# A change to a kernel

A Trainium2 kernel in raw Bass. Each change is traced through the code before it is run; then its result is given, and at the end why.

## The inputs

From the reference program:

~~~python
kernel_name = 'mk_flamingo_gated_d4_seqx_r8_9f570c'
~~~

The reference program's inputs, by name, type and shape:

~~~text
x: float32 [4, 512, 128]
ctx_1024: float32 [4, 154, 128]
mask_BxS2_bf1: bool [4, 154]
g_xattn: float32 [4]
g_ffn: float32 [4]
L0_xattn_Wq: float32 [128, 128]
L0_xattn_Wk: float32 [128, 128]
L0_xattn_Wv: float32 [128, 128]
L0_xattn_Wo: float32 [128, 128]
L0_xattn_q_norm_w: float32 [8]
L0_xattn_k_norm_w: float32 [8]
L0_ffn_gate_w: float32 [128, 8]
L0_ffn_gate_b: float32 [8]
L0_ffn_w1: float32 [8, 128, 512]
L0_ffn_b1: float32 [8, 512]
L0_ffn_w2: float32 [8, 512, 128]
L0_ffn_b2: float32 [8, 128]
L1_xattn_Wq: float32 [128, 1024]
L1_xattn_bq: float32 [1024]
L1_xattn_Wk: float32 [128, 1024]
L1_xattn_bk: float32 [1024]
L1_xattn_Wv: float32 [128, 1024]
L1_xattn_bv: float32 [1024]
L1_xattn_Wo: float32 [1024, 128]
L1_xattn_bo: float32 [128]
L1_xattn_ln_gamma: float32 [128]
L1_xattn_ln_beta: float32 [128]
L1_ffn_gate_w: float32 [128, 8]
L1_ffn_gate_up_w: float32 [8, 128, 512]
L1_ffn_down_w: float32 [8, 256, 128]
L2_xattn_Wq: float32 [128, 128]
L2_xattn_bq: float32 [128]
L2_xattn_Wk: float32 [128, 128]
L2_xattn_bk: float32 [128]
L2_xattn_Wv: float32 [128, 128]
L2_xattn_bv: float32 [128]
L2_xattn_Wo: float32 [128, 128]
L2_xattn_bo: float32 [128]
L2_ffn_w_ln1: float32 [128]
L2_ffn_Wq: float32 [128, 1024]
L2_ffn_Wkva: float32 [128, 48]
L2_ffn_Wkvb: float32 [16, 512]
L2_ffn_Wo: float32 [1024, 128]
L2_ffn_w_ln2: float32 [128]
L2_ffn_Wgate: float32 [128, 8]
L2_ffn_expert_bias: float32 [8]
L2_ffn_Wg: float32 [8, 128, 64]
L2_ffn_Wu: float32 [8, 128, 64]
L2_ffn_Wd: float32 [8, 64, 128]
L2_ffn_sWg: float32 [1, 128, 64]
L2_ffn_sWu: float32 [1, 128, 64]
L2_ffn_sWd: float32 [1, 64, 128]
L3_xattn_wq: float32 [8, 8]
L3_xattn_bq: float32 [8]
L3_xattn_wk: float32 [8, 8]
L3_xattn_bk: float32 [8]
L3_xattn_wv: float32 [8, 8]
L3_xattn_bv: float32 [8]
L3_xattn_wo: float32 [128, 128]
L3_xattn_bo: float32 [128]
L3_ffn_gate_w: float32 [16, 128]
L3_ffn_w_gate_up: float32 [16, 128, 128]
L3_ffn_w_down: float32 [16, 64, 128]
L3_ffn_shared_w_gate: float32 [352, 128]
L3_ffn_shared_w_up: float32 [352, 128]
L3_ffn_shared_w_down: float32 [128, 352]
L3_ffn_shared_gate_w: float32 [1, 128]
~~~

## The kernel

This version passes the check below. Parts that the changes do not touch are left out, as marked.

~~~python
from contextlib import ExitStack
import concourse.bass as bass
from concourse import mybir
import numpy as np
F32 = mybir.dt.float32
BF16 = mybir.dt.bfloat16
U8 = mybir.dt.uint8
ALU = mybir.AluOpType
ACT = mybir.ActivationFunctionType
X_AXIS = mybir.AxisListType.X
P = 128
D = 128
B = 4
SEQ = 512
# ... lines 15 to 49 left out
        self.psum = ctx.enter_context(nc.psum_tensor("psum", [P, 8, 512], F32))
    def sb(self, name, shape, dt=F32):
# ... lines 52 to 154 left out
        self.eng, self.sem, self.per, self.trip, self.n = eng, sem, per_trip, trip, 0
# ... lines 156 to 163 left out
def rows_rstd(core, name, dve_sem, act_sem, rms=False):
# ... lines 165 to 180 left out
def wide_attention(core, L, w, gate, loaded, n_loads, late_loads, slots_out, slots_gate, grouped):
    nc, psum = core.nc, core.psum
    DK, G = 64, 2
# ... lines 184 to 187 left out
    H0, H1, OV, OUT = 4, 5, 6, 7
    scale = float(DK) ** -0.5
# ... lines 190 to 193 left out
    with ExitStack() as scope:
        def sb(name, shape, dt=F32):
# ... lines 196 to 203 left out
        total = sb("total", [P, 2, G, QT])
# ... lines 205 to 207 left out
        pT = sb("pT", [P, 3, G, SEQ])
# ... lines 209 to 223 left out
        with nc.Block() as block:
# ... lines 225 to 230 left out
            def _(pool):
# ... lines 232 to 241 left out
                for n in range(NS):
# ... lines 243 to 246 left out
                    inv = total[:, n % 2].rearrange("p j t -> p (j t)")
# ... lines 248 to 266 left out
            def _(pe):
# ... lines 268 to 299 left out
                def turned(m):
                    pe.wait_ge(s["nm"], m + 1)
                    if m:
                        pe.wait_ge(s["pt"], 2 * m)
                    for j in range(G):
                        for t in range(QT):
                            last = nc.tensor.transpose(psum[:, H0 + j, t * P:(t + 1) * P], pm[:, m % 2, j, t, :], core.ident[:])
                        last.then_inc(s["tr"], 1)
# ... lines 308 to 324 left out
                    nc.tensor.matmul(psum[:, OV, :], vt[:, b % 2, g * P:(g + 1) * P], tT[:], start=False, stop=True, skip_group_check=True).then_inc(s["pv"], 1)
# ... lines 326 to 511 left out
            def _(dve):
# ... lines 513 to 556 left out
                def turned(m):
                    if m >= 3:
                        dve.wait_ge(s["pv"], m - 2)
                    for j in range(G):
                        dve.wait_ge(s["tr"], 2 * m + j + 1)
                        nc.vector.tensor_copy(pT[:, m % 3, j, :], psum[:, H0 + j, :]).then_inc(s["pt"], 1)
# ... lines 563 to 568 left out
                        nc.vector.tensor_tensor(y[:], psum[:, OUT, :].rearrange("p (t d) -> p t d", d=D), xn[:, b % 3], ALU.add).then_inc(s["yr"], 1)
# ... lines 570 to 647 left out
def add_rows(core, v, b, src, gate, new, base=None):
    rb = core.resid[:, bass.ds(b * QT, QT), :].rearrange("p t d -> p (t d)") if base is None else base
    v.step(core.nc.vector.scalar_tensor_tensor(out=new[:].rearrange("p t d -> p (t d)"), in0=src,
                                               scalar=1.0 if gate is None else core.gate[:, gate:gate + 1],
                                               in1=rb, op0=ALU.mult, op1=ALU.add))
    v.done()
def keep_rows(core, v, b, new, parts, mv, dest=None):
# ... lines 655 to 668 left out
NK = 5
KP = NK * 32
# ... lines 671 to 676 stand in the diff
    DK, NG, QB = 8, 4, 3
    MAIN, SLOTS = 128, 5
    UNITS, WIDE = 12, 136
    TAILS = CTX - MAIN
    LANES, OUT, SUMS = 2, 6, 7
    scale = 128.0 ** -0.5 if plain else float(DK) ** -0.5
# ... lines 683 to 693 left out
    with ExitStack() as scope:
        def sb(name, shape, dt=F32):
# ... lines 696 to 698 left out
        qc = sb("qc", [P, 2, SEQ])
        kc = sb("kc", [P, B, KP])
# ... lines 701 to 706 left out
        pT = sb("pT", [P, 2 * NG, SEQ])
# ... lines 708 to 749 left out
        if dispatch:
            first_rows = xn[:].rearrange("p f t d -> p (f t) d")
            turned = [rb[:].rearrange("p a b -> p (a b)"), qf[:].rearrange("p t h d -> p (t h d)")]
            tmp = work_tiles(ra[:].rearrange("p a b -> p (a b)"), 2 * QT, dispatch.E)
        q_out = s["q_raw" if rope else "qc"]
        def unit(n):
            f, i = n // UNITS, n % UNITS
            if f == 0:
                r = i % 6 // 2
                return f, i // 6, i % 2, 3 * r, (3, 3, 2)[r], ((0, 6), (2, 4))[i // 2 % 2][i % 2]
            return f, i // 6, i // 3 % 2, 3 * (i % 3), (3, 3, 2)[i % 3], 0
        def rotated(on, v, x, rows, root, cs, sn, done):
            n = x.shape[1]
            shape, half = [rows, n, NG, DK * NG], DK * NG // 2
# ... lines 764 to 773 left out
            inv = root.rearrange("p (a c) -> p a c", c=NG).unsqueeze(2).to_broadcast([rows, n * NG, DK, NG])
# ... lines 775 to 780 left out
        with nc.Block() as block:
            @block.sync
            def _(sp):
                def keys_in(f0, f1):
                    sp.wait_ge(s["kc"], f1)
                    for j in range(NG):
                        sp.dma_start(k4[32 * j:32 * j + DK, :, f0:f1, :].rearrange("p c f k -> p c (f k)"), kc[32 * j:32 * j + 32, f0:f1, :]).then_inc(k_in[f0], 16)
                def queries_in(f):
                    sp.wait_ge(s["qc"], f + 1)
                    if f < QB:
                        sp.wait_ge(s["q_ones"], f + 1)
                    else:
                        sp.wait_ge(s["s2"], SLOTS * NG * (f - QB + 1))
                    for j in range(2 if f == 0 or f == 1 and rope else NG):
                        sp.dma_start(q4[32 * j:32 * j + DK, f % QB, :, :], qc[32 * j:32 * j + 32, f % 2, :]).then_inc(q_in[f], 16)
                    if f >= QB:
                        sp.dma_start(q4[9:128:32, f % QB, :, :], core.ones[0:1, 0:64].unsqueeze(1).to_broadcast([1, 128, 64])).then_inc(q_in[f], 16)
                def maxima_in(p):
# ... lines 799 to 808 stand in the diff
                sp.dma_start(k4[9:128:32, :, :, :], core.ones[0:1, 0:80].unsqueeze(1).to_broadcast([1, 128, 80])).then_inc(pen_in, 16)
# ... lines 810 to 815 stand in the diff
                maxima_in(0)
                if rope:
# ... lines 818 to 835 stand in the diff
                if plain:
                    hm = core.hmask[:].rearrange("p (c j) -> p c j", c=NG).unsqueeze(3).to_broadcast([P, NG, NG, DK])
                    for dst, src in ((wkp[:].rearrange("p j d c -> p c j d"), w["wk"]), (wqp[:].rearrange("p j d c -> p c j d"), w["wq"]),
                                     (wvb[:].rearrange("p (c j) d -> p c j d", c=NG), w["wv"])):
                        nc.gpsimd.tensor_tensor(dst, src[:].unsqueeze(1).unsqueeze(1).to_broadcast([P, NG, NG, DK]), hm, ALU.mult).then_inc(s["prep"], 1)
                if masked:
                    nc.gpsimd.tensor_copy(wqp[:], w["wq"][:].rearrange("p (c j d) -> p j d c", c=NG, j=NG)).then_inc(s["prep"], 1)
                nc.gpsimd.memset(kc[:, :, CTX:KP], 0.0).then_inc(s["k_zero"], 1)
                nc.gpsimd.memset(k4[:], 0.0).then_inc(s["k_zero"], 1)
                if rope:
                    for k, n in enumerate(("kn", "qn")):
                        rows, part = (KH, P)[k], DK // 2
                        cos, sin, cs, sn, wn = (w["kcos"], w["ksin"], kc_t, ks_t, w["kn"]) if k == 0 else (w["qcos"], w["qsin"], qc_t, qs_t, w["qn"])
                        m = cos.shape[1]
                        nc.gpsimd.tensor_scalar(neg[:, k, :], wn[:, part:DK], -1.0, None, ALU.mult).then_inc(s["tables"], 1)
                        pool.wait_ge(s["tables"], 5 * k + 1)
                        for x, (to, angle, by) in enumerate(((cs, cos, wn[0:rows, 0:part]), (cs, cos, wn[0:rows, part:DK]),
                                                             (sn, sin, neg[0:rows, k, :]), (sn, sin, wn[0:rows, 0:part]))):
                            own = to[:, :, x % 2 * 16:x % 2 * 16 + 16].rearrange("p m (d c) -> p m d c", c=NG)
                            nc.gpsimd.tensor_tensor(own, angle[:].unsqueeze(3).to_broadcast([rows, m, part, NG]),
                                                    by.unsqueeze(1).unsqueeze(3).to_broadcast([rows, m, part, NG]), ALU.mult).then_inc(s["tables"], 1)
# ... lines 857 to 891 left out
            def _(pe):
# ... lines 893 to 901 left out
                def lane(b, c, j):
                    pe.wait_ge(s["pt"], NG * (SLOTS * b + c) + j + 1)
                    return LANES + j
                def lane_read(b, c, j):
# ... lines 906 to 910 left out
                        pe.wait_ge(q_out, b + 3)
                    if c == 4 and j == 0 and b + 1 < B:
# ... lines 913 to 920 stand in the diff
                        last = nc.tensor.transpose(psum[:, bank, t * P:(t + 1) * P], xns[f][:, t, :], core.ident[:])
                    last.then_inc(s["xt_ps"], 1)
# ... lines 923 to 930 left out
                def keysT(f, bank):
                    pe.wait_ge(s["k_f"], (2 if masked else 1) * (f + 1))
                    pe.wait_ge(s["vt"], f + 1)
                    for x in range(2):
                        last = nc.tensor.transpose(psum[:, bank, x * KH:(x + 1) * KH], kf[:, f, x].rearrange("p h d -> p (h d)"), core.ident[0:KH, 0:KH])
                    last.then_inc(s["kt_ps"], 1)
                def queriesT(f, bank):
                    pe.wait_ge(s["q_f"], f + 1)
                    for t in range(QT):
                        last = nc.tensor.transpose(psum[:, bank, t * P:(t + 1) * P], qf[:, t].rearrange("p h d -> p (h d)"), core.ident[:])
                    last.then_inc(s["qt_ps"], 1)
                def first_scores(m):
                    if m == 0:
                        pe.wait_ge(k_in[0], 16 * NG)
                        pe.wait_ge(q_in[0], 16 * NG)
                        pe.wait_ge(pen_in, 32)
                        pe.wait_ge(q_out, 2)
                    if m == 1:
                        pe.wait_ge(s["vt"], B)
                        if masked:
                            pe.wait_ge(s["kc"], B)
                    if m >= 2:
                        pe.wait_ge(s["mx"], 2 * m - 2)
                    if m == 4:
                        pe.wait_ge(s["mrow"], 1)
                    _, half, _, off, count, _ = unit(2 * m)
                    for k in range(count):
                        c, t = 2 * half + (off + k) // QT, (off + k) % QT
                        for j in range(NG):
                            rows = slice(32 * j, 32 * j + 32)
                            bank = unit(2 * m + j // 2)[5] + j % 2
                            last = nc.tensor.matmul(psum[:, bank, k * CTX:(k + 1) * CTX], q4[rows, 0, c, t * P:(t + 1) * P],
                                                    k4[rows, c, 0, 0:CTX], start=True, stop=True)
                            if k == count - 1 and j % 2:
                                last.then_inc(s["sc"], 1)
# ... lines 966 to 988 left out
                def scoresT(b, c):
# ... lines 990 to 994 left out
                    for x in (range(c, c + 1) if c < NG else range(NG)):
                        for j in range(NG):
                            rows = slice(32 * j, 32 * j + 32)
                            if n and x in (0, c):
                                pe.wait_ge(s["pt"], NG * (n - 1) + j + 1)
# ... lines 1000 to 1007 left out
                def products(b, c):
# ... lines 1009 to 1011 left out
                    pe.wait_ge(s["pt"], NG * (n + 1))
                    if c == 0:
                        pe.wait_ge(s["vz"], b + 1)
# ... lines 1015 to 1021 stand in the diff
                        nc.tensor.matmul(psum[32 * j:32 * j + 32, OUT, :], vz[:, b, x:x + 32] if c < NG else vt[:, b, j].rearrange("p c d -> p (c d)"),
                                         pT[:, (n % 2) * NG + j, :], start=(c == 0), stop=(c == NG))
                def sums(b, c):
                    n = SLOTS * b + c
                    if n < 0:
# ... lines 1027 to 1032 stand in the diff
                    last.then_inc(s["pv"], 1)
                def output(b, bank):
                    if b < 0:
                        return
                    if b >= B - 2:
                        pe.wait_ge(s["mx"], UNITS * B)
# ... lines 1039 to 1068 left out
                if masked:
                    for f in range(1, B):
                        keysT(f, LANES + f)
                if rope:
                    keysT(0, 0)
                    queriesT(0, 1)
                    pe.wait_ge(s["kc"], 1)
                for m in range(4):
                    first_scores(m)
                max_rows(0, 0)
# ... lines 1079 to 1086 stand in the diff
                    nc.tensor.matmul(psum[:, OUT, 0:D], bvb[:], w["wo"][:], start=True, stop=True).then_inc(s["bias_ps"], 1)
                for b in range(B):
# ... lines 1089 to 1097 stand in the diff
                    sums(b - 1, NG)
                    if g < B:
                        rowsT(g, lane(b, 0, 1))
                    if router and ends:
# ... lines 1102 to 1105 left out
                    if router and ends:
                        router.logits(pe, 0, router.xnT, 1)
                    if dispatch and ends:
                        dispatch.rowsT(pe, 0, 0, xns[0], 0)
                    products(b, 0)
# ... lines 1111 to 1116 stand in the diff
                        dispatch.rowsT(pe, 0, 1, xns[1], 1)
                    if ends:
# ... lines 1119 to 1121 left out
                    if dispatch and ends:
                        dispatch.logits(pe, 0, turned, 0)
# ... lines 1124 to 1130 left out
                    if b and not ends:
                        output(b - 1, lane(b, 3, 1))
                    scores(f, 7, 8)
# ... lines 1134 to 1139 stand in the diff
                        dispatch.ranks(pe, 0, 0)
                    scoresT(b, 4)
# ... lines 1142 to 1150 stand in the diff
                    pe.wait_ge(s["added"], B - 1)
                    dispatch.rowsT(pe, 1, 2, dispatch.rows, 1)
                products(B - 1, NG)
                sums(B - 1, NG)
                if dispatch:
                    pe.wait_ge(dispatch.s["slot"], 1)
                    dispatch.logits(pe, 1, turned, 0)
                output(B - 1, 1)
            @block.scalar
            def _(act):
                def filled(x):
                    nc.scalar.activation(q4[:, x].rearrange("p c q -> p (c q)"), core.oneb[:, 0:1].to_broadcast([P, NG * SEQ]), ACT.Copy).then_inc(s["q_ones"], 1)
                def rowsT(f):
# ... lines 1164 to 1167 left out
                    nc.scalar.activation(xnT[:], psum[:, bank, :], ACT.Copy).then_inc(s["xt"], 1)
                def queries(f):
# ... lines 1170 to 1175 left out
                    else:
                        if f >= 2:
                            act.wait_ge(q_in[f - 2], 16 * NG)
                        nc.scalar.activation(qc[:, f % 2, :], psum[:, bank, :], ACT.Identity, bias=w["bqc"][:]).then_inc(s["qc"], 1)
# ... lines 1180 to 1182 left out
                def queries_in(f):
                    act.wait_ge(s["qc"], f + 1)
                    act.wait_ge(s["q_ones"], f + 1)
                    for j in (2, 3):
                        act.dma_start(q4[32 * j:32 * j + DK, f, :, :], qc[32 * j:32 * j + 32, f, :]).then_inc(q_in[f], 16)
# ... lines 1188 to 1191 left out
                def keysT(f, bank):
                    act.wait_ge(s["kt_ps"], f + 1)
                    nc.scalar.activation(kc[:, f, 0:CTX], psum[:, bank, 0:CTX], ACT.Copy).then_inc(s["kc"], 1)
                def queriesT(f):
# ... lines 1196 to 1202 stand in the diff
                        act.wait_ge(m_in[p - 2], 16)
                    nc.scalar.activation(mrow[:, p % 2, :], psum[0:2 * NG, LANES if p else 0, :], ACT.Copy, bias=1.0).then_inc(s["mrow"], 1)
                def exps(b, c):
                    n = SLOTS * b + c
                    if n >= 2:
                        act.wait_ge(s["pv"], n - 1)
                    for j in range(NG):
                        act.wait_ge(s["s2"], NG * n + j + 1)
                        nc.scalar.activation(pT[:, (n % 2) * NG + j, :], psum[:, LANES + j, :], ACT.Exp, scale=scale).then_inc(s["pt"], 1)
                def values(b):
                    if b < 0:
                        return
                    act.wait_ge(s["pv"], SLOTS * (b + 1))
                    if b:
                        act.wait_ge(s["on"], QT * b)
                    nc.scalar.activation(ov[:], psum[:, OUT, :], ACT.Copy).then_inc(s["ov"], 1)
                    nc.scalar.activation(rsum[:], psum[:, SUMS, :], ACT.Copy).then_inc(s["ov"], 1)
# ... lines 1220 to 1222 left out
                nc.scalar.activation(vz[:].rearrange("p f e -> p (f e)"), core.oneb[:, 0:1].to_broadcast([P, B * NG * WIDE]), ACT.Copy,
                                     scale=0.0).then_inc(s["vz_zero"], 1)
# ... lines 1225 to 1249 left out
                if masked:
                    for f in range(1, B):
                        keysT(f, LANES + f)
                if not rope:
                    nc.scalar.activation(bvb[:], core.oneb[:], ACT.Identity, scale=0.0, bias=w["bvc"][:]).then_inc(s["bvb"], 1)
                filled(2)
                if pending:
# ... lines 1257 to 1269 stand in the diff
                    if router and b == B - 1:
                        router.rows_out(act, 0, router.xnT[:], 1)
                    values(b - 1)
# ... lines 1273 to 1278 stand in the diff
                    exps(b, 2)
                    if dispatch and b == B - 1:
# ... lines 1281 to 1283 left out
                    if pending and b == 0:
                        late_root(3)
# ... lines 1286 to 1295 stand in the diff
                        dispatch.spread_root(act, 0)
                if dispatch:
                    dispatch.rows_out(act, 2, turned[0], 1)
                values(B - 1)
            @block.vector
            def _(dve):
# ... lines 1302 to 1341 left out
                def contexts(f):
# ... lines 1343 to 1360 left out
                    heads = vz[:, f].rearrange("p (c e) -> p c e", c=NG)[:, :, 0:P].rearrange("p c (j e) -> p c j e", j=NG)
# ... lines 1362 to 1377 left out
                def query_squares(f):
                    if not rope or f >= B:
                        return
                    dve.wait_ge(s["q_raw"], f + 1)
                    if f:
                        dve.wait_ge(s["q_f"], f)
                    squares(qf[:].rearrange("p t h d -> p t (h d)"), P, rq[:])
# ... lines 1385 to 1390 left out
                def query_inverted(f):
                    if rope and f < B:
                        inverted(2 if f == 0 else f + 3, rq[:])
# ... lines 1394 to 1405 left out
                def normalised(b, t0, t1):
                    if b < 0:
                        return
                    dve.wait_ge(s["ov"], 2 * (b + 1))
                    if b:
                        dve.wait_ge(s["out"], b)
                    cols = slice(t0 * P, t1 * P)
                    v.step(nc.vector.reciprocal(rsum[:, cols], rsum[:, cols]))
                    v.done()
                    for t in range(t0, t1):
                        own = slice(t * P, (t + 1) * P)
                        nc.vector.tensor_tensor(oT[:, own], ov[:, own], rsum[:, own], ALU.mult).then_inc(s["on"], 1)
# ... lines 1418 to 1484 left out
                if not rope:
                    dve.wait_ge(s["bias_ps"], 1)
                    nc.vector.tensor_tensor(gbo[:], psum[:, OUT, 0:D], w["bo"][:], ALU.add).then_inc(s["bias"], 1)
# ... lines 1488 to 1490 left out
                for b in range(B - 1):
# ... lines 1492 to 1498 left out
                    normalised(b - 1, 0, 1)
                    maxima(f, 2, 3)
# ... lines 1501 to 1516 stand in the diff
                    maxima(f, 8, 9)
                    kept_in_parts(b - 1, 1)
# ... lines 1519 to 1551 left out
    def __init__(self, core, scope, L, w, E, loaded, n_loads, extra=None, x1=None):
        self.core, self.nc, self.w, self.E = core, core.nc, w, E
# ... lines 1554 to 1558 left out
        def sb(name, shape, dt=F32):
# ... lines 1560 to 1577 left out
        core, s = self.core, self.s
# ... lines 1579 to 1596 left out
        nc, core, at0 = self.nc, self.core, 0 if rstd is self.rstd0 else f * QT
# ... lines 1598 to 1636 left out
        src = self.lg2[:] if r else le
# ... lines 1638 to 1657 left out
def experts(router, L, w, gate, units, loaded, n_loads, final=None):
    core, E, extra, x1 = router.core, router.E, router.extra, router.x1
    nc, psum = core.nc, core.psum
    NC = E + (extra == "sigmoid")
    NU = len(units)
    RESULT, OUT, ROUTE = 5, 6, 7
    FRONT, TURN, LOGITS, TOP1 = 0, 0, 1, 2
# ... lines 1665 to 1679 left out
    with ExitStack() as scope:
        def sb(name, shape, dt=F32):
# ... lines 1682 to 1698 left out
        with nc.Block() as block:
# ... lines 1700 to 1720 left out
            def _(pe):
# ... lines 1722 to 1747 left out
                def turned(b):
                    pe.wait_ge(s["outT"], b + 1)
                    if b:
                        pe.wait_ge(s["sum" if final is None else "ready"], b)
                    for t in range(QT):
                        last = nc.tensor.transpose(psum[:, RESULT, t * P:(t + 1) * P], outT[:, t * P:(t + 1) * P], core.ident[:])
                    last.then_inc(s["out"], 1)
# ... lines 1755 to 1906 left out
        self.core, self.nc, self.w = core, core.nc, w
# ... lines 1908 to 1913 left out
        def sb(name, shape, dt=F32):
# ... lines 1915 to 1917 left out
        self.lane = sb("lane", [P, 2, NT], mybir.dt.int32)
        self.spare = sb("spare", [P, 2, NT])
        self.tri = sb("tri", [P, P], BF16)
        self.before = sb("before", [P, 3, E], BF16)
# ... lines 1922 to 1950 left out
        core = self.core
# ... lines 1952 to 2040 left out
        for src, dst in ((slot, number), (kept, valid)):
# ... lines 2042 to 2051 left out
        nc.vector.tensor_scalar(self.core.slot_of[:, :, t0:t1], number, float(self.slots - 1), None, ALU.min).then_inc(s["of"], 1)
# ... lines 2053 to 2074 left out
def sparse_experts(dispatch, L, w, loaded, n_loads, b2, slots_out):
    core, capacity, slots_in = dispatch.core, dispatch.capacity, dispatch.slots_in
    nc, psum = core.nc, core.psum
    E, NC = 8, 4
    SLOTS = E * capacity
    UNITS = SLOTS // SEQ
    TILES = [(m, min(P, capacity - m * P)) for m in range((capacity + P - 1) // P)]
    LOGITS, RANK = 4, 5
    TURN, DOWN, UP = (0, 4), (1, 2), (5, 6, 7, 3)
# ... lines 2084 to 2088 left out
    with ExitStack() as scope:
        def sb(name, shape, dt=F32):
# ... lines 2091 to 2101 left out
        with nc.Block() as block:
# ... lines 2103 to 2120 left out
            def _(pe):
# ... lines 2122 to 2152 left out
                turned = 0
# ... lines 2154 to 2208 left out
class Grouped:
# ... lines 2210 to 2212 left out
        self.core, self.nc, self.w = core, core.nc, w
# ... lines 2214 to 2218 left out
        def sb(name, shape, dt=F32):
# ... lines 2220 to 2233 left out
        self.of = sb("of", [1, 2, self.ROOM], mybir.dt.uint32)
# ... lines 2235 to 2262 left out
        core, k = self.core, b // 2
# ... lines 2264 to 2299 left out
        src = lg2 if r else lg
# ... lines 2301 to 2330 left out
    def place(self, dve, v, k, bank):
# ... lines 2332 to 2334 left out
        part = self.work[:, 0:n * E].rearrange("p (a b) -> p a b", b=E)
# ... lines 2336 to 2358 left out
    def table(self, dve, v, k):
        nc, E, R = self.nc, self.E, self.ROOM
        shape = [1, R, E]
        part = self.work[0:1, 0:R * E].rearrange("p (i e) -> p i e", e=E)
# ... lines 2363 to 2392 left out
def grouped_experts(grouped, L, w, gate, loaded, n_loads, slots_out):
    core, nc, slots_in = grouped.core, grouped.core.nc, grouped.slots_in
    psum, g = core.psum, grouped.s
# ... lines 2396 to 2399 left out
    TURN, UP, HT, Y, ROUTE = 0, (1, 2), (3, 4), (5, 6), 7
# ... lines 2401 to 2409 left out
    with ExitStack() as scope:
        def sb(name, shape, dt=F32):
# ... lines 2412 to 2425 left out
        with nc.Block() as block:
            @block.sync
            def _(sp):
                def loads(k):
# ... lines 2430 to 2517 left out
            def _(act):
                def turned(q):
                    act.wait_ge(s["st_ps"], q + 1)
                    if q >= 2:
                        last = (q - 2) // QUADS * TILES + min((q - 2) % QUADS * 4 + 4, TILES)
                        act.wait_ge(s["up"], last)
                    m = in_quad(q) * P
                    nc.scalar.activation(xsT[:, q % 2, 0:m], psum[:, TURN, 0:m], ACT.Copy).then_inc(s["st"], 1)
# ... lines 2526 to 2606 left out
def causal_attention(core, L, w, x1, loaded, n_loads, router):
    nc, psum = core.nc, core.psum
    DK, NOPE, ROPE, R = 64, 32, 32, 16
    KEY = ROPE + R
    NG, NQUAD, HB = 8, 4, 4
    UNITS = 5
    PER = NQUAD * UNITS
    N = B * PER
    LAG = 3
    RING = 4
    TURN, VAL, IN = 4, 6, 7
    FRONT = 20
    AHEAD = 14
    REAL = FRONT - 1
    SPOT = [0, 3, 6, 7]
    POOL_TURNS, VEC_TURNS = {3: 0, 7: 2}, {6: (1, 0), 7: (1, 1), 10: (3, 0), 11: (3, 1)}
    LEAD = 6
    NEXT = (B - 1) * PER
# ... lines 2625 to 2637 stand in the diff
        qpad = View(core.projections[:].rearrange("p a e -> p (a e)"))[:].rearrange("p (t h e) -> p t h e", t=QT, e=DK)
        qT = core.spare[0][:].rearrange("p e f -> p (e f)").rearrange("p (g q) -> p g q", q=SEQ)
        oT = core.spare[1][:].rearrange("p e c d -> p (e c d)").rearrange("p (c q) -> p c q", q=SEQ)
# ... lines 2641 to 2652 left out
        pr = sb("pr", [P, RING, 2 * SEQ])
        pT = sb("pT", [P, 2, 10, HB, P])
        negmax = sb("negmax", [P, RING, 4])
        total = sb("total", [P, RING, 4])
# ... lines 2657 to 2693 left out
        with nc.Block() as block:
            @block.gpsimd
            def _(pool):
# ... lines 2697 to 2708 left out
                router.constants(nc.gpsimd)
                pool.wait_ge(s["fr"], count(10))
# ... lines 2711 to 2730 stand in the diff
                        if x == 1:
                            pool.wait_ge(s["fr"], count(k) + 1)
                            pool.wait_ge(s["qp"], 2 * (f - 1) + 1)
                            if f >= 2:
                                pool.wait_ge(s["pv"], NQUAD * (f - 1))
                            turn_keys(nc.gpsimd, v, rope_g, f).then_inc(s["krot"], 1)
                        if x in POOL_TURNS:
                            t = POOL_TURNS[x]
                            pool.wait_ge(s["fr"], count(FRONT * f + 3 + 2 * t) + 1)
                            pool.wait_ge(s["krot"], f + 1)
                            pool.wait_ge(s["qp"], 2 * (f - 1) + t // 2 + 1)
                            turn_queries(nc.gpsimd, v, rope_g, t).then_inc(s["qp"], 1)
            @block.tensor
            def _(pe):
# ... lines 2745 to 2780 left out
                def scores(i):
# ... lines 2782 to 2804 left out
                    else:
                        g = 2 * c + u // 2
                        for j in range(2):
                            rows = slice(DK * j, DK * j + DK)
                            nc.tensor.matmul(psum[:, bank + j, 0:3 * P], qT[rows, g, 2 * P:3 * P], kT[rows, b % 2, 0:3 * P], start=True, stop=True)
                        for j in range(2):
                            rows = slice(DK * j, DK * j + DK)
                            nc.tensor.matmul(psum[:, bank + j, 3 * P:SEQ], qT[rows, g, 0:P], kT[rows, b % 2, 0:P], start=False, stop=True,
                                             skip_group_check=True)
                        for j in range(2):
                            last = nc.tensor.matmul(psum[:, bank + j, 2 * P:SEQ], core.identb[:], future[:].rearrange("p a k -> p (a k)"),
# ... lines 2816 to 2822 stand in the diff
                        pe.wait_ge(s["fr"], count(AHEAD))
                    for n in range(8):
                        last = nc.tensor.transpose(psum[:, TURN + n // 4, n % 4 * P:(n % 4 + 1) * P], pr[:, m % RING, n * P:(n + 1) * P], core.ident[:])
                    last.then_inc(s["tr"], 1)
# ... lines 2827 to 2832 stand in the diff
                        pe.wait_ge(s["yr"], b)
                    for k in range(QT):
                        at0 = SPOT[k] + k if k < 3 else SPOT[3]
                        for j in range(HB):
                            last = nc.tensor.matmul(psum[32 * j:32 * j + 32, VAL, k * P:SEQ], kpad[:, b % 2, k, 0, ROPE:DK],
                                                    pT[:, q % 2, at0:at0 + QT - k, j, :], start=(k == 0), stop=(k == QT - 1), skip_group_check=True)
                    last.then_inc(s["pv"], 1)
# ... lines 2840 to 2888 left out
            def _(act):
# ... lines 2890 to 2932 left out
                def exps(i):
                    b, c, u = unit(i)
                    bank = 2 * (i % 2)
                    act.wait_ge(s["mx"], i + 1)
                    if i >= RING:
                        act.wait_ge(s["tr"], i - RING + 1)
                    for j in range(2):
                        if u == 4:
                            spans = [(2 * P * a, 2 * P * a + 2 * P, 2 * j + a) for a in range(2)]
                        elif u % 2 == 0:
                            spans = [(0, SEQ, j)]
                        else:
                            spans = [(0, 3 * P, j), (3 * P, SEQ, 2 + j)]
                        for lo, hi, e in spans:
                            ins = nc.scalar.activation(pr[:, i % RING, SEQ * j + lo:SEQ * j + hi], psum[:, bank + j, lo:hi], ACT.Exp,
                                                       bias=negmax[:, i % RING, e:e + 1], accum_out=total[:, i % RING, e:e + 1])
                    ins.then_inc(s["ex"], 1)
                def values(q):
                    act.wait_ge(s["pv"], q + 1)
# ... lines 2952 to 2962 stand in the diff
                        router.spread_root(act)
                    if i == NEXT + 8:
                        router.rows_out(act, 0, router.xnT[:], IN)
                    q = (i - LAG - UNITS) // UNITS
                    if i - LAG - UNITS >= 0 and (i - LAG - UNITS) % UNITS == 0 and q < B * NQUAD:
                        values(q)
            @block.vector
            def _(dve):
# ... lines 2971 to 3010 left out
                def maxima(i):
                    b, c, u = unit(i)
                    bank = 2 * (i % 2)
                    dve.wait_ge(s["sc"], i + 1)
                    if i >= RING:
                        dve.wait_ge(s["ex"], i - RING + 1)
# ... lines 3017 to 3026 left out
                    ins.then_inc(s["mx"], 1)
                def turned(m):
                    b, c, u = unit(m)
                    q = m // UNITS
                    dve.wait_ge(s["tr"], m + 1)
                    if q >= 2 and u == 0:
# ... lines 3033 to 3044 stand in the diff
                    ins.then_inc(s["pt"], 1)
                def inverted(n):
                    b, c, u = unit(n)
                    m = 2 if u in (0, 2) else 4
                    dve.wait_ge(s["ex"], n + 1)
                    nc.vector.reciprocal(total[:, n % RING, 0:m], total[:, n % RING, 0:m]).then_inc(s["rs"], 1)
# ... lines 3051 to 3058 left out
                for t in range(QT - 1):
                    dve.wait_ge(s["fr"], 2 + 2 * (t + 1))
                    turn_queries(nc.vector, v, rope_d, t).then_inc(s["qd"], 1)
                    dve.wait_ge(s["qd"], t + 1)
                for i in range(N + LAG + 3):
# ... lines 3064 to 3083 left out
                    if 1 <= f < B and x in VEC_TURNS:
                        t, part = VEC_TURNS[x]
# ... lines 3086 to 3091 left out
                    b, part = (i - LAG - 2) // PER - 1, (i - LAG - 2) % PER
# ... lines 3093 to 3098 left out
def build(nc, io):
    with ExitStack() as ctx:
        core = Core(nc, ctx)
        loads, late_loads, layers = [], [], []
        def load(L, w, sem, name, shape, src, dt=F32, dst=None):
# ... lines 3104 to 3123 left out
        L, w, sem = "L0x", {}, core.sem("L0x_loaded")
# ... lines 3125 to 3140 left out
        L, w, sem = "L0f", {}, core.sem("L0f_loaded")
# ... lines 3142 to 3145 left out
        core.arena = core.sb("expert_arena", [P, 2 * 8 * 512])
        core.arena_used = 0
# ... lines 3148 to 3160 left out
        L, w, sem = "L1x", {}, core.sem("L1x_loaded")
        n0 = len(loads) + len(late_loads)
        core.projections = core.sb("projections", [P, 4, H * 64])
# ... lines 3164 to 3177 left out
        L, w, sem = "L1f", {}, core.sem("L1f_loaded")
# ... lines 3179 to 3183 left out
        core.spare = w["gu"], w["dn"]
# ... lines 3185 to 3193 left out
        L, w, sem = "L2x", {}, core.sem("L2x_loaded")
# ... lines 3195 to 3210 left out
        L, w, sem = "L2a", {}, core.sem("L2a_loaded")
# ... lines 3212 to 3220 left out
        L, w, sem = "L2f", {}, core.sem("L2f_loaded")
# ... lines 3222 to 3239 left out
        L, w, sem = "L3x", {}, core.sem("L3x_loaded")
# ... lines 3241 to 3251 left out
        L, w, sem = "L3f", {}, core.sem("L3f_loaded")
# ... lines 3253 to 3270 left out
        setup(core, io, [x for x in loads if x[3] == 0], first)
# ... lines 3272 to 3339 left out
~~~

## The check

Each version is built for the chip and then run in the instruction-level simulator with its race detector on. The run must end, and the outputs must be finite and agree with the reference within bounds. A version can fail by a data race, a semaphore race, a deadlock, NaN or inf, wrong values, a read of memory that it has not written, or a refusal by the build. The simulator fills memory that was never written with NaN and refuses most reads of bytes that still belong to an earlier tile. The race detector takes semaphore waits and drains, with what follows from them, as order. Queue order serves between TensorE's matmuls and transposes, except in the row-tile case below; on another engine it does not order a compute instruction's write after an earlier compute instruction's read, whatever the distance. It also counts as data races, when nothing orders them, two engines on one PSUM bank and 32-partition quadrant, reads included; two matmuls from different row tiles of one tiling mode into one bank and quadrant; and two Pool instructions in which different Q7 cores both read or both write the same 16 partitions, the cores being counted from each operand's start partition. A wait on an engine's compute instruction covers its earlier compute instructions. Most reads of SBUF or PSUM bytes last written under another tensor's name are refused, padding included.

## Change 1, to the kernel above

~~~diff
--- before.py
+++ after.py
@@ -671,6 +671,10 @@
 KH = KP // 2
 PART = 32
 PAD_PENALTY = -1e30
+LOAD_SHARES = [8, 22, 8, 16, 8, 18, 10, 10]
+def load_places(loads):
+    cost = np.array([int(np.prod(dst.shape)) * 4 + 200000 for dst, _, _, _ in loads], dtype=float)
+    return (np.cumsum(cost) - cost) / max(cost.sum(), 1.0)
 def narrow_attention(core, L, w, gate, kind, loaded, n_loads, late_loads=(), router=None, dispatch=None, pending=None):
     nc, psum = core.nc, core.psum
     rope, masked, plain = kind == "rope", kind == "mask", kind == "plain"
@@ -799,10 +803,12 @@
                     f, c0 = p // 2, 2 * (p % 2)
                     sp.wait_ge(s["mrow"], p + 1)
                     sp.dma_start(q4[9:128:32, f % QB, c0:c0 + 2, :], mrow[:, p % 2, :]).then_inc(m_in[p], 16)
-                def later(part, of):
+                def later(part):
+                    ends = np.cumsum([0] + LOAD_SHARES) / sum(LOAD_SHARES)
                     with nc.allow_non_contiguous_dma(reason="bias columns by head group"):
-                        for dst, src, sem, _ in late_loads[len(late_loads) * part // of:len(late_loads) * (part + 1) // of]:
-                            sp.dma_start(dst, src).then_inc(sem, 16)
+                        for (dst, src, sem, _), at_share in zip(late_loads, load_places(late_loads)):
+                            if ends[part] <= at_share < ends[part + 1]:
+                                sp.dma_start(dst, src).then_inc(sem, 16)
                 sp.wait_ge(s["k_zero"], 2)
                 if masked:
                     sp.wait_ge(s["pen"], 1)
@@ -810,6 +816,7 @@
                 sp.dma_start(k4[8:128:32, :, :, :], pen64[:] if masked else core.pen64[:]).then_inc(pen_in, 16)
                 keys_in(0, 1)
                 queries_in(0)
+                later(0)
                 if not rope:
                     queries_in(1)
                     keys_in(1, B)
@@ -818,18 +825,19 @@
                     keys_in(1, 2)
                     queries_in(1)
                 maxima_in(1)
-                later(0, 3)
+                later(1)
                 for b in range(B - 1):
                     f, g = b + 1, b + 2
                     if g < B and not rope:
                         queries_in(g)
+                    if g < B and rope:
+                        keys_in(g, g + 1)
                     maxima_in(2 * f)
                     if g < B and rope:
-                        keys_in(g, g + 1)
                         queries_in(g)
+                    later(2 + 2 * b)
                     maxima_in(2 * f + 1)
-                    if b < 2:
-                        later(1 + b, 3)
+                    later(3 + 2 * b)
             @block.gpsimd
             def _(pool):
                 pool.wait_ge(loaded, 16 * n_loads)
@@ -913,8 +921,10 @@
                         pe.wait_ge(s["mrow"], 2 * b + 3)
                     if c == 4 and j == 1 and 1 <= b < B - 1:
                         pe.wait_ge(s["added"], b)
-                    if c == 0 and j < 2 and rope and 1 <= b < B - 1:
-                        pe.wait_ge(s["kc" if j == 0 else "qc"], b + 2)
+                    if c == 2 and j == 1 and rope and b + 2 < B:
+                        pe.wait_ge(s["kc"], b + 3)
+                    if c == 4 and j == 2 and rope and b + 2 < B:
+                        pe.wait_ge(s["qc"], b + 3)
                 def rowsT(f, bank):
                     pe.wait_ge(s["xn"], f + 1)
                     for t in range(QT):
@@ -1015,7 +1025,9 @@
                         pe.wait_ge(s["vt"], b + 1)
                         if b:
                             pe.wait_ge(s["ov"], 2 * b - 1)
-                        elif not rope:
+                        elif rope:
+                            pe.wait_ge(s["qc"], 2)
+                        else:
                             pe.wait_ge(s["bias"], 1)
                     for j in range(NG):
                         x = c * P + 32 * j
@@ -1027,6 +1039,8 @@
                         return
                     if b and c == 0:
                         pe.wait_ge(s["ov"], 2 * b)
+                    elif rope and c == 0:
+                        pe.wait_ge(s["kc"], 2)
                     for j in range(NG):
                         last = nc.tensor.matmul(psum[32 * j:32 * j + 32, SUMS, :], core.oz[:, c, :] if c < NG else core.ot[:].rearrange("p c d -> p (c d)"),
                                                 pT[:, (n % 2) * NG + j, :], start=(c == 0), stop=(c == NG))
@@ -1079,8 +1093,10 @@
                 for m in range(4, 6):
                     first_scores(m)
                 if rope:
+                    pe.wait_ge(s["mx"], UNITS - 2)
+                    keysT(1, SUMS)
+                    queriesT(1, OUT)
                     pe.wait_ge(s["mx"], UNITS)
-                    keysT(1, 0)
                 if not rope:
                     pe.wait_ge(s["mx"], UNITS)
                     pe.wait_ge(s["bvb"], 1)
@@ -1089,9 +1105,6 @@
                     f, g = b + 1, b + 2
                     ends = b == B - 1
                     scoresT(b, 0)
-                    if b == 0 and rope:
-                        queriesT(1, 1)
-                        pe.wait_ge(s["kc"], 2)
                     products(b - 1, NG)
                     scores(f, 0, 1)
                     max_rows(2 * b + 1, lane(b, 0, 0))
@@ -1111,6 +1124,8 @@
                     scores(f, 2, 3)
                     if g < B:
                         queries(g, lane(b, 1, 0))
+                    if rope and g < B:
+                        keysT(g, lane(b, 1, 1))
                     sums(b, 0)
                     if dispatch and ends:
                         pe.wait_ge(s["added"], B - 2)
@@ -1134,6 +1149,8 @@
                     if f < B:
                         max_rows(2 * f, lane(b, 3, 0))
                     sums(b, 2)
+                    if rope and g < B:
+                        queriesT(g, lane(b, 3, 2))
                     scores(f, 8, 9)
                     if dispatch and ends:
                         pe.wait_ge(dispatch.s["lg"], 1)
@@ -1142,9 +1159,6 @@
                     scores(f, 9, 10)
                     products(b, 3)
                     scores(f, 10, 11)
-                    if rope and g < B:
-                        keysT(g, lane(b, 4, 0))
-                        queriesT(g, lane(b, 4, 1))
                     sums(b, 3)
                     scores(f, 11, 12)
                 if dispatch:
@@ -1196,7 +1210,7 @@
                     act.wait_ge(s["qt_ps"], f + 1)
                     if f >= 2:
                         act.wait_ge(q_in[f - 2], 16 * NG)
-                    nc.scalar.activation(qc[:, f % 2, :], psum[:, 1 if f < 2 else LANES + 1, :], ACT.Copy).then_inc(s["qc"], 1)
+                    nc.scalar.activation(qc[:, f % 2, :], psum[:, (1, OUT, LANES + 2, LANES + 2)[f], :], ACT.Copy).then_inc(s["qc"], 1)
                 def max_rows(p):
                     act.wait_ge(s["mt_ps"], p + 1)
                     if p >= 2:
@@ -1257,13 +1271,12 @@
                     late_root(2)
                 max_rows(0)
                 if rope:
-                    keysT(1, 0)
+                    keysT(1, SUMS)
+                    queriesT(1)
+                    queries_in(1)
                 for b in range(B):
                     f, g = b + 1, b + 2
                     exps(b, 0)
-                    if b == 0 and rope:
-                        queriesT(1)
-                        queries_in(1)
                     max_rows(2 * b + 1)
                     if g < B:
                         rowsT(g)
@@ -1273,6 +1286,8 @@
                     exps(b, 1)
                     if g < B:
                         queries(g)
+                    if rope and g < B:
+                        keysT(g, LANES + 1)
                     if dispatch and b == B - 1:
                         for x in range(2):
                             dispatch.rows_out(act, x, turned[x], x)
@@ -1286,10 +1301,9 @@
                     exps(b, 3)
                     if f < B:
                         max_rows(2 * f)
+                    if rope and g < B:
+                        queriesT(g)
                     exps(b, 4)
-                    if rope and g < B:
-                        keysT(g, LANES)
-                        queriesT(g)
                     if router and b == B - 2:
                         router.spread_root(act)
                     if dispatch and b == B - 2:
@@ -1501,16 +1515,16 @@
                     if pending and b == 0:
                         completed(3, (2,))
                     normalised(b - 1, 1, 2)
+                    query_squares(g)
                     maxima(f, 3, 4)
                     if pending and b == 0:
                         completed(3, (3,))
-                    query_squares(g)
                     maxima(f, 4, 5)
+                    query_inverted(g)
                     normalised(b - 1, 2, 3)
                     maxima(f, 5, 6)
                     normalised(b - 1, 3, 4)
                     maxima(f, 6, 7)
-                    query_inverted(g)
                     added(b - 1)
                     maxima(f, 7, 8)
                     kept_in_parts(b - 1, 0)
@@ -2625,13 +2639,16 @@
     scale = float(DK) ** -0.5
     s = {n: nc.alloc_semaphore(f"{L}_{n}") for n in (
         "var", "sd", "vec", "gvec", "rv", "rms", "const", "wqn", "wt_ps", "wt", "wa_ps", "wp", "wo_ps", "wvo", "xr", "fp", "fr", "krot",
-        "qd", "qp", "sc", "mx", "ex", "rs", "nm", "tr", "pt", "pv", "o", "out", "yr")}
+        "qd", "qp", "sc", "mx", "ex", "rs", "nm", "nm_act", "tr", "pt", "pt_act", "pv", "o", "out", "yr")}
     def unit(i):
         return i // PER, i % PER // UNITS, i % UNITS
     def count(k):
         return REAL * (k // FRONT) + k % FRONT - (k % FRONT > 11)
     def front_bank(k):
         return (IN + count(k)) % 8 if k < AHEAD else IN
+    by_act = [n for n in range(N) if 1 <= (AHEAD + n) // FRONT < B and (AHEAD + n) % FRONT - 1 in POOL_TURNS]
+    def act_to(n):
+        return sum(x <= n for x in by_act)
     with ExitStack() as scope:
         def sb(name, shape, dt=F32):
             return scope.enter_context(nc.sbuf_tensor(f"{L}_{name}", shape, dt))
@@ -2711,20 +2728,21 @@
                 turn_queries(nc.gpsimd, v, rope_g, QT - 1).then_inc(s["qp"], 1)
                 for n in range(N):
                     b, c, u = unit(n)
-                    pool.wait_ge(s["rs"], n + 1)
-                    mine = pr[:, n % RING]
-                    inv = total[:, n % RING]
-                    if u == 4:
-                        x = mine.rearrange("p (a k) -> p a k", a=4)
-                        ins = nc.gpsimd.tensor_tensor(x, x, inv.unsqueeze(2).to_broadcast([P, 4, 2 * P]), ALU.mult)
-                    elif u % 2 == 0:
-                        x = mine.rearrange("p (a k) -> p a k", a=2)
-                        ins = nc.gpsimd.tensor_tensor(x, x, inv[:, 0:2].unsqueeze(2).to_broadcast([P, 2, SEQ]), ALU.mult)
-                    else:
-                        x = mine.rearrange("p (a k) -> p a k", a=2)
-                        nc.gpsimd.tensor_tensor(x[:, :, 0:3 * P], x[:, :, 0:3 * P], inv[:, 0:2].unsqueeze(2).to_broadcast([P, 2, 3 * P]), ALU.mult)
-                        ins = nc.gpsimd.tensor_tensor(x[:, :, 3 * P:], x[:, :, 3 * P:], inv[:, 2:4].unsqueeze(2).to_broadcast([P, 2, P]), ALU.mult)
-                    ins.then_inc(s["nm"], 1)
+                    if n not in by_act:
+                        pool.wait_ge(s["rs"], n + 1)
+                        mine = pr[:, n % RING]
+                        inv = total[:, n % RING]
+                        if u == 4:
+                            x = mine.rearrange("p (a k) -> p a k", a=4)
+                            ins = nc.gpsimd.tensor_tensor(x, x, inv.unsqueeze(2).to_broadcast([P, 4, 2 * P]), ALU.mult)
+                        elif u % 2 == 0:
+                            x = mine.rearrange("p (a k) -> p a k", a=2)
+                            ins = nc.gpsimd.tensor_tensor(x, x, inv[:, 0:2].unsqueeze(2).to_broadcast([P, 2, SEQ]), ALU.mult)
+                        else:
+                            x = mine.rearrange("p (a k) -> p a k", a=2)
+                            nc.gpsimd.tensor_tensor(x[:, :, 0:3 * P], x[:, :, 0:3 * P], inv[:, 0:2].unsqueeze(2).to_broadcast([P, 2, 3 * P]), ALU.mult)
+                            ins = nc.gpsimd.tensor_tensor(x[:, :, 3 * P:], x[:, :, 3 * P:], inv[:, 2:4].unsqueeze(2).to_broadcast([P, 2, P]), ALU.mult)
+                        ins.then_inc(s["nm"], 1)
                     k = AHEAD + n
                     f, x = k // FRONT, k % FRONT
                     if f < B and f:
@@ -2816,7 +2834,12 @@
                                                     start=False, stop=True, skip_group_check=True)
                     last.then_inc(s["sc"], 1)
                 def turned(m):
-                    pe.wait_ge(s["nm"], m + 1)
+                    if m in by_act:
+                        pe.wait_ge(s["nm_act"], act_to(m))
+                    else:
+                        pe.wait_ge(s["nm"], m + 1 - act_to(m))
+                    if m > NEXT:
+                        pe.wait_ge(s["pt_act"], m - NEXT)
                     if m:
                         pe.wait_ge(s["pt"], m)
                     else:
@@ -2827,6 +2850,8 @@
                 def values(q):
                     b, c = q // NQUAD, q % NQUAD
                     pe.wait_ge(s["pt"], UNITS * (q + 1))
+                    if b == B - 1:
+                        pe.wait_ge(s["pt_act"], UNITS * (c + 1))
                     if q:
                         pe.wait_ge(s["o"], q)
                     if b and c == 0:
@@ -2952,11 +2977,42 @@
                     if q >= NQUAD and q % NQUAD == 0:
                         act.wait_ge(s["out"], q // NQUAD)
                     nc.scalar.activation(oT[:, q % NQUAD, :], psum[:, VAL, :], ACT.Copy).then_inc(s["o"], 1)
+                def turned(m):
+                    b, c, u = unit(m)
+                    q = m // UNITS
+                    act.wait_ge(s["tr"], m + 1)
+                    act.wait_ge(s["pv"], q - 1)
+                    src = psum[:, TURN:TURN + 2, :]
+                    if u == 4:
+                        ins = nc.scalar.activation(pT[:, q % 2, 1:5:3, 1::2, :], src[:, 1, :].rearrange("p (a k x) -> p k a x", a=2, k=2), ACT.Copy)
+                    else:
+                        t, head = 3 if u % 2 == 0 else 2, u // 2 * 2 + 1
+                        nc.scalar.activation(pT[:, q % 2, t:t + 7:3, head, :], src[:, 1, 0:3 * P].rearrange("p (k x) -> p k x", x=P), ACT.Copy)
+                        ins = nc.scalar.activation(pT[:, q % 2, 7 if t == 3 else 0, head, :], src[:, 1, 3 * P:SEQ], ACT.Copy)
+                    ins.then_inc(s["pt_act"], 1)
+                def normalised(n):
+                    b, c, u = unit(n)
+                    act.wait_ge(s["rs"], n + 1)
+                    for j in range(2):
+                        if u == 4:
+                            spans = [(2 * P * a, 2 * P * a + 2 * P, 2 * j + a) for a in range(2)]
+                        elif u % 2 == 0:
+                            spans = [(0, SEQ, j)]
+                        else:
+                            spans = [(0, 3 * P, j), (3 * P, SEQ, 2 + j)]
+                        for lo, hi, e in spans:
+                            part = pr[:, n % RING, SEQ * j + lo:SEQ * j + hi]
+                            ins = nc.scalar.activation(part, part, ACT.Copy, scale=total[:, n % RING, e:e + 1])
+                    ins.then_inc(s["nm_act"], 1)
                 for k in range(AHEAD):
                     front(k)
                 for i in range(N + LAG + 3):
+                    if NEXT <= i - LAG < N:
+                        turned(i - LAG)
                     if i < N:
                         exps(i)
+                    if i - 1 in by_act:
+                        normalised(i - 1)
                     if AHEAD + i < B * FRONT:
                         front(AHEAD + i)
                     if i == NEXT + 2:
@@ -3033,12 +3089,13 @@
                         dve.wait_ge(s["pv"], q - 1)
                     src = psum[:, TURN:TURN + 2, :]
                     if u == 4:
-                        for j in range(2):
+                        for j in range(1 if m >= NEXT else 2):
                             ins = nc.vector.tensor_copy(pT[:, q % 2, 1:5:3, j::2, :],
                                                         src[:, j, :].rearrange("p (a k x) -> p k a x", a=2, k=2))
                     else:
                         t = 3 if u % 2 == 0 else 2
-                        heads = slice(u // 2 * 2, u // 2 * 2 + 2)
+                        n = 1 if m >= NEXT else 2
+                        heads, src = slice(u // 2 * 2, u // 2 * 2 + n), src[:, 0:n]
                         nc.vector.tensor_copy(pT[:, q % 2, t:t + 7:3, heads, :],
                                               src[:, :, 0:3 * P].rearrange("p j (k x) -> p k j x", x=P))
                         ins = nc.vector.tensor_copy(pT[:, q % 2, 7 if t == 3 else 0, heads, :], src[:, :, 3 * P:SEQ])
~~~

### Trace

**Step 1. Hunks in order.**
- `load_places`, `LOAD_SHARES`: SP late loads go from three parts to eight.
- SP: `later(0)` comes before the loop, and rope `keys_in(g, g+1)` comes before `maxima_in(2 * f)`.
- PE `lane_read`: new waits at (c=2, j=1) and (c=4, j=2).
- PE `products`/`sums` at b=0: waits on `qc` 2 and `kc` 2.
- PE and ACT, rope: frame 1 transposes go to SUMS (7) and OUT (6). Later frames use lanes 3 (keys) and 4 (queries).
- DVE: `query_squares(g)` and `query_inverted(g)` run earlier.
- Causal layer: `nm_act`, `pt_act` and `by_act`. ACT normalises some units and copies TURN+1 in the last batch, while DVE copies only TURN there.

**Step 2. Do the eight load parts cover each load once?** The shares sum to 100, so `ends` runs 0, 0.08, 0.30, 0.38, 0.54, 0.62, 0.80, 0.90, 1.0. The calls are 0 and 1, then for b=0,1,2 parts 2,4,6 and 3,5,7. `(np.cumsum(cost) - cost) / max(cost.sum(), 1.0)` starts at 0 and stays below 1, and the half-open test `ends[part] <= at_share < ends[part + 1]` gives each load one part. An empty list does not divide by zero. Part 7 follows `maxima_in(7)`, which needs `mrow` 8. PE and ACT both do `max_rows(2 * b + 1)` for b=3 ahead of `dispatch.logits` and `rows_out`, so loads needed there are not blocked behind them. What the late destinations alias is left out. No fault on printed lines.

**Step 3. Are banks 6 and 7 free for frame 1's transposes?** `unit(n)` for f=0 gives bank pairs for i=0..11: 0,6,2,4,0,6,2,4,0,6,2,4. The last unit on 6,7 is i=9. `pe.wait_ge(s["mx"], UNITS - 2)` waits for 10, so units 0..9 have been read, taking one `mx` per unit as `2 * m - 2` does. Units 10 and 11 use banks 2 to 5. The scores of m=5 were issued before this, so `mx` 12 can still arrive.

**Step 4. Who reads 6 and 7, and when are they overwritten?** ACT runs `keysT(1, SUMS)`, then `queriesT(1)`, whose tuple `(1, OUT, LANES + 2, LANES + 2)[f]` gives 6 for f=1. `products(0, 0)` writes OUT after `qc` 2, and `sums(0, 0)` writes SUMS after `kc` 2. Frames 0 and 1 each give one increment, so 2 is frame 1's copy. Both guards stand before the first write. ACT issues these ahead of `exps(0, 0)`, whose scores PE issues after the transposes. PE needs `k_f` 2 and `q_f` 2; the producers of frame 1 are left out. `queries_in(1)` on ACT waits for `qc` 2, met by the line above it, and `q_ones` 2 from its own fills.

**Step 5. Later frames, b=0, g=2.** PE calls `keysT(2, lane(0, 1, 1))`: `lane` waits for `pt` 4·1+1+1=6, so bank 3 has been read by ACT's exp of (0,1,1). ACT reads `LANES + 1` = 3 and raises `kc` to 3. The next score into bank 3 is c=2, j=1, where `pe.wait_ge(s["kc"], b + 3)` asks for 3. Queries: `lane(0, 3, 2)` is bank 4, ACT's tuple gives LANES+2=4, `qc` becomes 3, and c=4, j=2 waits for 3. At b=1, g=3 both counts are 4; at b=2 `b + 2 < B` is false and no transpose is issued. Other lanes used at c=1 and c=3 are j=0 and j=1 respectively, so no collision. The removed waits at c=0 belonged to the removed c=4 transposes; nothing is left unguarded.

**Step 6. Does the earlier query work close a cycle?** DVE waits in `query_squares(g)` after unit 2 of f. ACT's `queries(g)` comes after `exps(b, 1)`, and PE's `queries(g, lane(b, 1, 0))` follows `scores(f, 2, 3)`, so unit 3's maxima are not needed. `query_inverted(g)` follows unit 4. The ACT root it may need is in left-out lines; the printed tail from `exps(b, 3)` on holds none for it. PE's `queriesT(g)` is after `sums(b, 2)`, later than both. `qc[:, 0]` for f=2 is rewritten only after `q_in[0]` is full.

**Step 7. SP order.** `keys_in(g)` needs `kc` g+1, made in iteration b after `exps(b, 1)`. `maxima_in(2f)` needs `max_rows(2f)` after `exps(b, 3)`; `queries_in(g)` needs `queriesT(g)`, right behind it on ACT. SP's new order matches ACT's. For g=3 the wait on `s2` 20 is batch 0's scores, long done.

**Step 8. Which units does ACT normalise?** `(AHEAD + n) % FRONT - 1` must be 3 or 7: 14+n = 24, 28, 44, 48, 64, 68, so n = 10, 14, 30, 34, 50, 54. Pool skips these. For m=10 PE waits for `nm_act` 1; for m=11, `nm` 12−1=11, exactly Pool's count for n=0..11 without 10. For m=79, `nm` is 80−6=74. The counts agree.

**Step 9. Is ACT's in-place scaling ordered?** `normalised(n)` waits for `rs` n+1; DVE's `inverted` waits for `ex` n+1 before it, so both ACT's own `pr` writes and the reciprocal are complete. Ring reuse in `exps(n+4)` waits for `tr`, which follows `nm_act`. Spans match those of `exps`. A per-partition scale is a [P,1] operand, which the Trainium skill's ScalarE page allows. ACT waits after `exps(n + 1)`, so scores through n+2 can run; DVE's slot for `inverted` is left out, but `by_act` puts ACT's call at front positions 5 and 9, which `VEC_TURNS` (6, 7, 10, 11) does not use.

**Step 10. Split of the last batch's copies.** For m≥60 DVE reads bank 4 and ACT bank 5, so no bank is shared. Even u: t=3 gives slots 3,6,9, plus 7. Odd u: 2,5,8, plus 0. DVE takes head `u // 2 * 2`, ACT the next. For u=4 slots are 1,4; DVE has `0::2`, ACT `1::2`. In the DVE tuple assignment the right side still uses the old `src`. Shapes: [P,3,P] from 384 columns, [P,P], and [P,2,2,P], all equal on both sides.

**Step 11. Waits of that split.** PE at m=60 needs `pt` 60 only, as DVE read both banks of m=59. At m=61 it needs `pt` 61 and `pt_act` 1; at m=79, 79 and 19. `values(12)` needs `pt` 65 and `pt_act` 5; q=15 needs 80 and 20. ACT's overwrite of `pT[q % 2]` waits for `pv` q−1, the reader q−2. ACT turns m=64 at i=67 and evacuates q=12 at i=68, so the order does not cycle. At i=63 ACT waits for `tr` 61, needing units up to 60, exponentiated before.

**Step 12. Weighing.** No printed line shows a fault. The riskiest new access is `queriesT` reading OUT before `products(0, 0)` overwrites it, closed by `pe.wait_ge(s["qc"], 2)`. The remaining doubt is left-out code: late-load destinations, and DVE's slots for `inverted` and the root. The forecast is a pass.

Verdict before the run: it passes the check (chance of passing: 83 in 100).

### Result

The version passed the check. It also gave the right result on a Trainium2 chip.

## Why change 1 passed

A near version failed with a data race:

~~~text
PsumBankConflict: PSUM bank conflict (core 0): DVE READ(psum) and the earlier PE WRITE(psum) both use PSUM bank 7, partitions 0-31, and nothing orders them: the earlier instruction is PE instruction #108 and engine DVE is only synchronized with PE instructions through #106.
Prior Instruction I-600 :  PE Matmult out=[dt.float32@psum_set+3664:[[4096, 128], [1, 80]]] in=[dt.float32@ident_set:[[128, 80], [1, 80]], dt.float32@L0x_kf_set+384:[[1024, 80], [1, 128]]] start_tensor_calc=True stop_tensor_calc=True is_transpose=True tile_size=(128, 128) tile_position=(0, 0)  update:S[L0x_kt_ps]++1
[cut]
~~~

From that version to this one:

~~~diff
--- before.py
+++ after.py
@@ -1091,9 +1091,9 @@
                     first_scores(m)
                 max_rows(0, 0)
-                first_scores(4)
+                for m in range(4, 6):
+                    first_scores(m)
                 if rope:
+                    pe.wait_ge(s["mx"], UNITS - 2)
                     keysT(1, SUMS)
-                first_scores(5)
-                if rope:
                     queriesT(1, OUT)
                     pe.wait_ge(s["mx"], UNITS)
~~~

The easiest place to break is the move of frame 1's transposes into the banks that the first-frame scores use. `unit(n)` puts unit 9 on the pair starting at bank 6, so `first_scores(4)` (units 8 and 9) writes 6 and 7, and DVE's maxima then read them.

`keysT(1, SUMS)` writes bank 7 and `queriesT(1, OUT)` bank 6. The line that keeps this right is `pe.wait_ge(s["mx"], UNITS - 2)`: ten increments mean that units 0 to 9 have been read. It also stands after `first_scores(5)`, which needs only `mx` 8, so DVE can go on.

The near version ran `keysT(1, SUMS)` straight after `first_scores(4)`, whose own wait on `mx` is for 6 and covers units 0 to 5. The message names the PE transpose #108 on bank 7: offset 3664 is 7·512+80, the second key transpose, raising `L0x_kt_ps`. DVE was synchronized only through #106. The reader is likely unit 9's maxima, the only first-frame bank-7 read that `mx` 6 leaves open; the message does not name it.

The deciding rule, two engines unordered on one bank and quadrant, comes from the message and the stated check. The Trainium skill's PSUM page says the same collision is a hardware error.

The trace in hindsight. The forecast was right. Step 3 decided it: it placed unit 9 on banks 6 and 7 and read `mx` 10 as units 0 to 9 done, which is the order that the near version lacked.

Step 5 is false in "Other lanes used at c=1 and c=3 are j=0 and j=1 respectively": at c=3 the printed code uses j=0 too, in `max_rows(2 * f, lane(b, 3, 0))`. Lane j=2 is still apart from both.

Step 12 ranked `queriesT` on OUT and the `qc` wait highest; the near run points at bank 7 and the `mx` wait instead.

Steps 2, 6 and 9 rested partly on left-out lines: load destinations, the query root, the slots of `inverted` and the index behind `VEC_TURNS`. The pass settles those for the simulator, and the chip gave the right result.

To carry over. When a transpose is moved into a PSUM bank that another engine is still reading, map each unit to its banks and check that a wait before the write counts past the last reader of that bank.
